# A change to a kernel

A Trainium2 kernel in raw Bass. Each change is traced through the code before it is run; then its result is given, and at the end why.

## The inputs

From the reference program:

~~~python
kernel_name = 'mk_gnn_preln_d4_gnn_r16_1c521f'
~~~

The reference program's inputs, by name, type and shape:

~~~text
x: float32 [3125, 256]
src: int32 [103125]
dst: int32 [103125]
edge_attr_18: float32 [103125, 18]
edge_attr_64: float32 [103125, 64]
edge_type_8: int32 [103125]
edge_weight: float32 [103125]
L0_gnn_Wqkv: float32 [256, 512]
L0_gnn_bqkv: float32 [512]
L0_gnn_Wk_rpe: float32 [18, 128]
L0_gnn_bk_rpe: float32 [128]
L0_gnn_Wq_rpe: float32 [18, 128]
L0_gnn_bq_rpe: float32 [128]
L1_gnn_Wq: float32 [256, 256]
L1_gnn_bq: float32 [256]
L1_gnn_Wk: float32 [256, 256]
L1_gnn_bk: float32 [256]
L1_gnn_Wv: float32 [256, 256]
L1_gnn_bv: float32 [256]
L1_gnn_We: float32 [64, 32]
L1_gnn_be: float32 [32]
L1_gnn_Wo: float32 [256, 256]
L1_gnn_bo: float32 [256]
L1_gnn_ln1_g: float32 [256]
L1_gnn_ln1_b: float32 [256]
L1_gnn_ln2_g: float32 [256]
L1_gnn_ln2_b: float32 [256]
L1_gnn_W1: float32 [256, 1024]
L1_gnn_b1: float32 [1024]
L1_gnn_W2: float32 [1024, 256]
L1_gnn_b2: float32 [256]
L1_gnn_alpha: float32 [1]
L1_gnn_beta: float32 [1]
L2_gnn_weight: float32 [8, 256, 256]
L2_gnn_gamma: float32 [256]
L2_gnn_beta: float32 [256]
L3_gnn_W: float32 [256, 256]
L3_gnn_attn_l: float32 [4, 64]
L3_gnn_attn_r: float32 [4, 64]
L3_gnn_bias: float32 [256]
~~~

## The kernel

This version passes the check below. Parts that the changes do not touch are left out, as marked.

~~~python
from contextlib import ExitStack, contextmanager
import concourse.bass as bass
from concourse import mybir
F32 = mybir.dt.float32
BF16 = mybir.dt.bfloat16
I32 = mybir.dt.int32
ALU = mybir.AluOpType
ACT = mybir.ActivationFunctionType
AX_X = mybir.AxisListType.X
P = 128
N, DIM, E = 3125, 256, 103125
BN = P - 2
NB = -(-N // BN)
# ... lines 14 to 22 left out
PAIRS = G // 2
# ... lines 24 to 39 left out
LN_EPS = 1e-5
class Order:
    def __init__(self, label, attrs, width, **words):
        self.label, self.attrs, self.width, self.words = label, attrs, width, words
class Layer:
    def __init__(self, kind, heads, order, q_width, koff):
        self.kind, self.heads, self.order = kind, heads, order
        self.q_width, self.koff = q_width, koff
        self.msg_width = DIM + heads
        self.out_width = DIM + 2 * heads
@contextmanager
def phase(nc, label):
    sems = []
    with ExitStack() as ctx:
        class Ph:
            @staticmethod
            def sbuf(name, shape, dt=F32):
                return ctx.enter_context(nc.sbuf_tensor(f"{label}_{name}", shape, dt))
            @staticmethod
            def sem(name):
                s = nc.alloc_semaphore(f"{label}_{name}")
                sems.append(s)
                return s
            @staticmethod
            def block():
                return nc.Block()
        yield Ph
        nc.clear_and_free_semaphores(sems)
        nc.all_engine_barrier()
def bc(ap, n):
    return ap.unsqueeze(len(ap.shape)).to_broadcast([*ap.shape, n])
def repeated(eng, count):
    yield 0
    with eng.Fori(1, count) as step:
        yield step
def build_constants(nc, C):
    with phase(nc, "const") as ph:
        pool_step = ph.sem("pool_step")
        with ph.block() as block:
            @block.gpsimd
            def _(pool):
                n = [0]
                def link(ins):
                    n[0] += 1
                    ins.then_inc(pool_step, 1)
                    pool.wait_ge(pool_step, n[0])
                for ident in (C.ident, C.ident_b):
                    link(pool.memset(ident[:], 0.0))
                    link(pool.affine_select(out=ident[:], in_=ident[:], compare_op=ALU.not_equal, fill=1.0,
                                            base=0, pattern=[[-1, P]], channel_multiplier=1))
                for tri, sign in ((C.lower, 1), (C.upper, -1)):
                    link(pool.memset(tri[:], 1.0))
                    link(pool.affine_select(out=tri[:], in_=tri[:], compare_op=ALU.is_gt, fill=0.0,
                                            base=0, pattern=[[-sign, P]], channel_multiplier=sign))
                link(pool.memset(C.to_next[:], 0.0))
                link(pool.affine_select(out=C.to_next[:], in_=C.to_next[:], compare_op=ALU.not_equal, fill=1.0,
                                        base=1, pattern=[[-1, P]], channel_multiplier=1))
                link(pool.affine_select(out=C.to_next[:], in_=C.to_next[:], compare_op=ALU.not_equal, fill=-1.0,
                                        base=0, pattern=[[-1, P]], channel_multiplier=1))
                link(pool.memset(C.ones[:], 1.0))
                link(pool.memset(C.zeros_b[:], 0.0))
                link(pool.iota(C.iota_i[:], pattern=[[1, P]], base=0, channel_multiplier=0))
                link(pool.tensor_copy(C.iota[:], C.iota_i[:]))
                link(pool.tensor_copy(C.iota_b[:], C.iota[:]))
                for odd in range(2):
                    link(pool.tensor_copy(C.columns[:, odd, :], C.iota[:]))
                for i in range(2):
                    link(pool.memset(C.columns[:, 1, BN + i:BN + i + 1], float(BN + 1 - i)))
                link(pool.iota(C.iota_i[:, 0:1], pattern=[[0, 1]], base=0, channel_multiplier=-1))
                link(pool.tensor_copy(C.minus_p[:], C.iota_i[:, 0:1]))
                link(pool.memset(C.far_blank[:, 0:DIM + MOST_HEADS], 0.0))
                link(pool.memset(C.far_blank[:, DIM + MOST_HEADS:DIM + 2 * MOST_HEADS], -BIG))
                for order in C.orders:
                    link(pool.memset(order.blank[:], 0.0))
                    for word, value in (("seg", BLANK_SEG), ("lo", BLANK_LO)):
                        link(pool.memset(order.blank[:, :, order.words[word]:order.words[word] + 1], value))
class EdgeKeys:
    def __init__(self, order, key, other):
        self.order, self.key, self.other = order, key, other
def sort_all(nc, C, A, x, by_src, by_dst, projected, kv0, q0):
# ... lines 120 to 126 stand in the diff
    FA = A["edge_attr_64"].shape[1]
    HALF = G // 2
    KV = kv0.shape[1]
    QW = q0.shape[2]
    QSCALE = 8 ** -0.5
    def at(j, b):
        return lambda k, o: j * (ROUND * k) + (b * k + o)
    def turn_of(j, b):
        return j * (ROUND // 2) + b // 2
    def opening(j, b, n):
        return isinstance(j, int) and j * ROUND + b < n
    def steps(eng, body):
        for j in repeated(eng, ROUNDS):
            for b in range(ROUND):
                body(j, b, (j, b + 1) if b + 1 < ROUND else (j + 1, 0), False)
        body(ROUNDS, 0, None, True)
    def fill_blank(eng, order):
        eng.dma_start(order.rec[0:EP].rearrange("(s p c) w -> p s (c w)", p=P, c=G),
                      order.blank[:].rearrange("p c w -> p (c w)").unsqueeze(1).to_broadcast([P, STEPS, G * order.width])
                      ).then_inc(order.blanked, 16)
    def rows_main(dram):
        return dram[0:MAIN * P, :].rearrange("(p j) a -> p j a", j=MAIN)
    def rows_rest(dram):
        return dram[MAIN * P:MAIN * P + RCOL * P, :].rearrange("(g p) a -> p g a", p=P)
    with phase(nc, "sort") as ph:
        src_i, dst_i, type_i = (ph.sbuf(name, [P, TI], I32) for name in ("src_i", "dst_i", "type_i"))
        weight = ph.sbuf("weight", [P, TI])
        rel_i = ph.sbuf("rel_i", [P, TI], I32)
        hi_i = ph.sbuf("hi_i", [P, TI], I32)
        lo_i = ph.sbuf("lo_i", [P, TI], I32)
        keys_of = (EdgeKeys(by_src, src_i, dst_i), EdgeKeys(by_dst, dst_i, src_i))
        for K in keys_of:
            name = K.order.label
            K.hi_b, K.lo_b = ph.sbuf(f"{name}_hi", [P, TI], BF16), ph.sbuf(f"{name}_lo", [P, TI], BF16)
            K.seg = ph.sbuf(f"{name}_seg", [P, TI])
            K.rec = ph.sbuf(f"{name}_rec", [P, ROUND, G, K.order.width])
            K.seg_prev, K.seg_head = ph.sbuf(f"{name}_prev", [P, TB]), ph.sbuf(f"{name}_head", [P, TB])
        hot_hi = ph.sbuf("hot_hi", [P, 2, HALF, P, 2], BF16)
        hot_lo = ph.sbuf("hot_lo", [P, 2, HALF, P, 2], BF16)
        hot_hi_t = ph.sbuf("hot_hi_t", [P, 2, G, P])
        hist = ph.sbuf("hist", [NB, P])
        cum = ph.sbuf("cum", [NB, P])
        full_i = ph.sbuf("full_i", [NB, 2], I32)
        room = ph.sbuf("room", [NB, 1])
        before_row = ph.sbuf("before_row", [NB, 1])
        end_row = ph.sbuf("end_row", [NB, 1])
        duo_i = ph.sbuf("duo_i", [NB, T // 2], I32)
        duo_f = ph.sbuf("duo_f", [NB, T // 2])
        behind = ph.sbuf("behind", [NB, T // 2])
        duo_at = ph.sbuf("duo_at", [1, T // 2])
        duo_hi = ph.sbuf("duo_hi", [1, STEPS])
        duo_lo = ph.sbuf("duo_lo", [1, STEPS])
        starts = ph.sbuf("starts", [NB, P])
        table = ph.sbuf("table", [P, 2, P])
        junk = ph.sbuf("junk", [P, G, 3 * P], BF16)
        earlier = ph.sbuf("earlier", [P, 2, P], BF16)
        base = ph.sbuf("base", [P, 2, G])
        rank = ph.sbuf("rank", [P, 2, G])
        pos_i = ph.sbuf("pos_i", [P, ROUND, G], I32)
        key_cur = ph.sbuf("key_cur", [P, 2, G])
        halves = ph.sbuf("halves", [P, 2, G, 2], BF16)
        ident_hi = ph.sbuf("ident_hi", [P, P], BF16)
        next_hi = ph.sbuf("next_hi", [P, 2, HALF, NB, 2], BF16)
        next_lo = ph.sbuf("next_lo", [P, 2, HALF, P, 2], BF16)
        round_hi = ph.sbuf("round_hi", [P, 2, ROUND, HALF, NB, 2], BF16)
        round_lo = ph.sbuf("round_lo", [P, 2, ROUND, HALF, P, 2], BF16)
        iota_twice = ph.sbuf("iota_twice", [P, P, 2], BF16)
        feat = ph.sbuf("feat", [P, ROUND, G, FA])
        feat_t = ph.sbuf("feat_t", [P, 2, HALF, P])
        feat_out = ph.sbuf("feat_out", [P, 2, G, H])
        duo_w = ph.sbuf("duo_w", [P, 2 * H])
        stats = ph.sbuf("stats", [P, 6])
        moments = ph.sbuf("moments", [P, 2])
        root = ph.sbuf("root", [P, 3])
        shift = ph.sbuf("shift", [P, 1])
        cur = ph.sbuf("cur", [P, DIM])
        cur_t = ph.sbuf("cur_t", [P, 2, P])
        qkv_w = ph.sbuf("qkv_w", [P, 2, QW + KV])
        qkv_b = ph.sbuf("qkv_b", [P, QW + KV])
        kv_row = ph.sbuf("kv_row", [P, KV])
# ... lines 207 to 282 left out
        def lay_out(dve, O, counts, done):
            dve.wait_ge(sums, 4 * done + 1)
            link(dve, dve.tensor_copy(hist[:], counts))
            link(dve, dve.tensor_tensor_scan(cum[:], C.ones[0:NB, :], hist[:], 0.0, ALU.mult, ALU.add))
            link(dve, dve.tensor_scalar(full_i[:, 0:1], cum[:, P - 1:P], float(DUO - 1), None, ALU.add))
            link(dve, dve.tensor_scalar(full_i[:, 1:2], full_i[:, 0:1], 8, None, ALU.arith_shift_right))
            dve.tensor_scalar(room[:], full_i[:, 1:2], float(DUO), None, ALU.mult).then_inc(starts_ready, 1)
            dve.wait_ge(starts_ready, 3 * done + 1)
            dve.wait_ge(sums, 4 * done + 2)
            link(dve, dve.tensor_copy(before_row[:], ps[0:NB, 1, 0:1]))
            dve.scalar_tensor_tensor(out=starts[:], in0=cum[:], scalar=before_row[:], in1=hist[:],
                                     op0=ALU.add, op1=ALU.subtract).then_inc(starts_ready, 1)
            link(dve, dve.tensor_tensor(end_row[:], before_row[:], room[:], ALU.add))
            dve.tensor_scalar(behind[:], duo_f[:], end_row[:], None, ALU.is_ge).then_inc(starts_ready, 1)
            dve.wait_ge(sums, 4 * done + 4)
            dve.tensor_scalar(O.has_edges[:], ps[:, 2, 0:NB], 0.0, None, ALU.is_gt)
            link(dve, dve.tensor_scalar(duo_at[:], ps[0:1, 3, 0:T // 2], float(NB - 1), None, ALU.min))
            duo = duo_at[:].rearrange("o (s m) -> o m s", m=PAIRS)
            link(dve, dve.scalar_tensor_tensor(out=duo_hi[:], in0=duo[:, 3], scalar=32.0, in1=duo[:, 2], op0=ALU.mult, op1=ALU.add))
            link(dve, dve.scalar_tensor_tensor(out=duo_lo[:], in0=duo[:, 1], scalar=32.0, in1=duo[:, 0], op0=ALU.mult, op1=ALU.add))
            dve.scalar_tensor_tensor(out=O.duo_block[:], in0=duo_hi[:], scalar=1024.0, in1=duo_lo[:], op0=ALU.mult, op1=ALU.add)
# ... lines 304 to 309 left out
        with ph.block() as block:
# ... lines 311 to 316 left out
            def _(dve):
# ... lines 318 to 338 left out
                lay_out(dve, by_src, ps[0:NB, 0, 0:P], 0)
# ... lines 340 to 348 left out
            def _(pe):
                pe.matmul(ps[0:NB, 0, 0:P], C.zeros_b[:, 0:NB], C.zeros_b[:], start=True, stop=False,
                          skip_group_check=True)
                def count(ready, r, steps_in):
                    pe.wait_ge(hist_ready, ready)
                    for b in range(steps_in):
                        for c in range(G):
                            last = pe.matmul(ps[0:NB, 0, 0:P], round_hi[:, r, b, c // 2, :, c % 2], round_lo[:, r, b, c // 2, :, c % 2],
                                             start=False, stop=False, skip_group_check=True)
# ... lines 358 to 363 left out
                pe.matmul(ps[0:NB, 0, 0:P], C.zeros_b[:, 0:NB], C.zeros_b[:], start=False, stop=True,
                          skip_group_check=True).then_inc(sums, 1)
                lay_out_sums(pe, 0)
        def scatter(K, attr_dram, words, beside):
# ... lines 368 to 387 left out
            with ph.block() as block:
                @block.sync
                def _(sp):
                    def body(j, b, ahead, tail):
# ... lines 392 to 402 left out
                        beside.sync(sp, j, b, tail)
                    steps(sp, body)
                    beside.sync_end(sp)
                @block.gpsimd
                def _(pool):
                    pool.wait_ge(O.blanked, 16)
                    def body(j, b, ahead, tail):
                        pool.wait_ge(words_ready, at(j, b)(1, 1))
                        pool.wait_ge(attrs_in[b // 2], j * 16 + (32 if tail else 16))
                        for d in range(PAIRS):
                            pool.wait_ge(pos_ready, at(j, b)(PAIRS, d + 1))
# ... lines 414 to 417 left out
                    steps(pool, body)
                    for b in range(ROUND):
                        pool.wait_ge(scattered[b], (ROUNDS + (b == 0)) * P)
                @block.scalar
                def _(act):
                    act.copy(table[0:NB, 0, :], starts[:]).then_inc(table_ready, 1)
                    beside.scalar_start(act)
                    def keys(j, b):
                        u, cols = b % 2, bass.ds(at(j, b)(G, 0), G)
                        act.copy(key_cur[:, u, :], K.key[:, cols])
                        act.copy(halves[:, u, :, 0], K.hi_b[:, cols])
                        act.copy(halves[:, u, :, 1], K.lo_b[:, cols]).then_inc(seg_ready, 1)
                    def turn(j, b, h):
                        act.wait_ge(turned, at(j, b)(2, h + 1))
                        act.copy(hot_hi_t[0:NB, b % 2, 4 * h:4 * h + 4, :], ps[0:NB, 0, :].rearrange("k (c e) -> k c e", c=4)
                                 ).then_inc(turned_copied, 1)
                    def record_words(j, b):
                        cols = bass.ds(at(j, b)(G, 0), G)
                        act.wait_ge(scattered[b], j * P)
                        act.sem_inc(words_begun, 1)
                        for w, src, whole in words:
                            last = act.copy((reci if whole else rec)[:, b, :, O.words[w]], src[:, cols])
                        last.then_inc(words_ready, 1)
                    keys(0, 0)
                    turn(0, 0, 0)
                    turn(0, 0, 1)
                    record_words(0, 0)
                    def body(j, b, ahead, tail):
                        n = at(j, b)
                        for d in range(PAIRS):
                            act.wait_ge(table_moved, n(PAIRS, d + 1))
                            act.wait_ge(looked_up, n(G, 2 * d))
                            act.copy(table[0:NB, (d + 1) % 2, :], ps[0:NB, TABLE, 0:P]).then_inc(table_ready, 1)
                            if ahead and d == 0:
                                if not opening(j, b, 1):
                                    act.wait_ge(pos_ready, n(PAIRS, 0))
                                keys(*ahead)
                            if ahead and d in (1, 2):
                                turn(*ahead, d - 1)
                            beside.scalar(act, j, b, d, tail)
                        if ahead:
                            record_words(*ahead)
                    steps(act, body)
                    beside.scalar_end(act)
                @block.vector
                def _(dve):
                    def one_hots(j, b):
                        position_ones(dve, K, hot_hi[:, b % 2, :, 0:NB, :], hot_lo[:, b % 2], bass.ds(at(j, b)(G, 0), G), hot_ready)
                    one_hots(0, 0)
                    def positions(j, b, d):
                        n, u, pair = at(j, b), b % 2, slice(2 * d, 2 * d + 2)
                        if d == 0:
                            dve.wait_ge(scattered[b], j * P)
                        dve.wait_ge(ranked, n(2, d // 2 + 1))
                        for i in range(2):
                            dve.wait_ge(row_used[i], n(4, d + 1))
                        dve.tensor_tensor(pos_i[:, b, pair], base[:, u, pair], rank[:, u, pair], ALU.add).then_inc(pos_ready, 1)
                    def body(j, b, ahead, tail):
                        n, u = at(j, b), b % 2
                        for h in range(2):
                            dve.wait_ge(keys_ready, n(2, h + 1))
                            for c in range(4 * h, 4 * h + 4):
                                first, mates = (0, P) if c % 2 else (1, 0)
                                end = P * (c % 4) + P
                                last = dve.scalar_tensor_tensor(out=junk[:, c, 0:P + mates].rearrange("p (t e) -> p t e", e=P),
                                                                in0=ps[:, 4 + h, end - P - mates:end].rearrange("p (t e) -> p t e", e=P),
                                                                scalar=key_cur[:, u, c:c + 1], in1=earlier[:, first:2, :],
                                                                op0=ALU.is_equal, op1=ALU.mult, accum_out=rank[:, u, c:c + 1])
                            last.then_inc(ranked, 1)
                            for c in range(4 * h, 4 * h + 4):
                                dve.wait_ge(looked_up, n(G, c + 1))
                                dve.scalar_tensor_tensor(out=junk[:, c, 2 * P:3 * P], in0=ps[:, 2 + c % 2, 0:P], scalar=1.0,
                                                         in1=hot_lo[:, u, c // 2, :, c % 2], op0=ALU.mult, op1=ALU.mult,
                                                         accum_out=base[:, u, c:c + 1]).then_inc(row_used[c % 2], 1)
                                if c % 4 >= 2:
                                    positions(j, b, c // 4 * 2 + c % 4 - 2)
                                if c == 1 and ahead:
                                    one_hots(*ahead)
                        beside.vector(dve, j, b, tail)
                    steps(dve, body)
# ... lines 498 to 504 stand in the diff
                    def turn(j, b, h):
                        pe.wait_ge(hot_ready, at(j, b)(2, 2))
                        if not opening(j, b, 1) or h:
                            pe.wait_ge(turned_copied, at(j, b)(2, h))
                        for c in range(4):
                            last = pe.matmul(ps[:, 0, P * c:P * c + P], hot_hi[:, b % 2, 2 * h + c // 2, :, c % 2], C.ident_b[:],
                                             start=True, stop=True)
                        last.then_inc(turned, 1)
                    def keys(j, b, h, first=False):
                        pe.wait_ge(seg_ready, at(j, b)(1, 1))
                        if not first:
                            pe.wait_ge(ranked, at(j, b)(2, h) - 1)
                        for c in range(4):
                            for i, rows in enumerate((ident_hi, C.ident_b)):
                                last = pe.matmul(ps[:, 4 + h, P * c:P * c + P], halves[:, b % 2, 4 * h + c, i:i + 1].to_broadcast([P, P]),
                                                 rows[:], start=(i == 0), stop=(i == 1))
                        last.then_inc(keys_ready, 1)
                    turn(0, 0, 0)
                    turn(0, 0, 1)
                    keys(0, 0, 0, True)
                    keys(0, 0, 1, True)
                    def body(j, b, ahead, tail):
                        n, u = at(j, b), b % 2
# ... lines 528 to 535 stand in the diff
                            last.then_inc(table_moved, 1)
                            for c in (2 * d, 2 * d + 1):
                                pe.wait_ge(row_used[c % 2], n(4, c // 2))
                                pe.matmul(ps[:, 2 + c % 2, 0:P], hot_hi_t[:, u, c, :], table[:, d % 2, :],
                                          start=True, stop=True).then_inc(looked_up, 1)
                            if ahead and d in (1, 2):
                                turn(*ahead, d - 1)
# ... lines 543 to 548 stand in the diff
        next_ready = ph.sem("next_ready")
        next_used = ph.sem("next_used")
        class FirstPass:
            @staticmethod
            def sync(sp, j, b, tail):
                if not opening(j, b, ROUND):
                    sp.wait_ge(feat_turned, at(j, b)(1, 1) - ROUND)
                if not tail:
                    sp.dma_start(feat[:, b], rows_main(feat_dram)[:, bass.ds(at(j, b)(G, 0), G), :]).then_inc(feat_in[b], 16)
                else:
                    sp.dma_start(feat[:, b, 0:RCOL, :], rows_rest(feat_dram)).then_inc(feat_in[b], 16)
                    sp.dma_start(feat[0:RLAST, b, RCOL, :], feat_dram[E - RLAST:E, :]).then_inc(feat_last, 16)
            @staticmethod
            def sync_end(sp):
                pass
            @staticmethod
            def vector(dve, j, b, tail):
                u = b % 2
                if not opening(j, b, 2):
                    dve.wait_ge(next_used, at(j, b)(1, 0) - 1)
                position_ones(dve, keys_of[1], next_hi[:, u], next_lo[:, u], bass.ds(at(j, b)(G, 0), G), next_ready)
            @staticmethod
            def vector_end(dve):
                pass
            @staticmethod
            def tensor_start(pe):
                pe.wait_ge(duo_in, 32)
# ... lines 576 to 582 stand in the diff
            def tensor_count(cls, pe, j, b):
                if opening(j, b, 1):
                    return
                pe.wait_ge(next_ready, at(j, b)(2, 0))
                cls.count(pe, (b + 1) % 2, range(G)).then_inc(next_used, 1)
            @staticmethod
            def multiply(pe, j, b):
                pe.wait_ge(feat_taken, at(j, b)(1, 1))
                for i in range(HALF):
                    last = pe.matmul(ps[:, SPARE, 2 * H * i:2 * H * i + 2 * H], feat_t[:, b % 2, i, :], duo_w[:], start=True, stop=True)
                last.then_inc(feat_made, 1)
            @classmethod
            def tensor(cls, pe, j, b, d, tail):
                if d == 0 and not opening(j, b, 1):
                    cls.multiply(pe, *((j, b - 1) if b else (j - 1, ROUND - 1)))
                if d == 2:
                    if tail:
                        pe.wait_ge(feat_last, 16)
                    pe.wait_ge(feat_in[b], j * 16 + 16)
                    if not opening(j, b, 1):
                        pe.wait_ge(feat_staged, at(j, b)(1, 0))
                    for i in range(HALF):
                        last = pe.transpose(ps[:, SPARE, P * i:P * i + P], feat[:, b, 2 * i:2 * i + 2, :].rearrange("p c a -> p (c a)"),
                                            C.ident[:])
                    last.then_inc(feat_turned, 1)
            @classmethod
            def tensor_end(cls, pe):
# ... lines 610 to 616 stand in the diff
                fill_blank(act, by_dst)
            @staticmethod
            def stage(act, j, b):
                act.wait_ge(feat_made, at(j, b)(1, 1))
                act.wait_ge(feat_stored[b % 2], turn_of(j, b) * 16)
                act.copy(feat_out[:, b % 2], ps[:, SPARE, 0:HALF * 2 * H].rearrange("p (c w) -> p c w", c=G)).then_inc(feat_staged, 1)
            @classmethod
            def scalar(cls, act, j, b, d, tail):
                last = None if opening(j, b, 1) else ((j, b - 1) if b else (j - 1, ROUND - 1))
                if d == 1 and last:
                    cls.stage(act, *last)
                if d == 2 and last:
                    act.wait_ge(feat_staged, at(*last)(1, 1))
                    act.dma_start(rows_main(projected)[:, bass.ds(at(*last)(G, 0), G), :], feat_out[:, last[1] % 2]
                                  ).then_inc(feat_stored[last[1] % 2], 16)
                if d == 3:
                    act.wait_ge(feat_turned, at(j, b)(1, 1))
                    act.copy(feat_t[:, b % 2], ps[:, SPARE, :].rearrange("p (i e) -> p i e", i=HALF)).then_inc(feat_taken, 1)
            @classmethod
            def scalar_end(cls, act):
                cls.stage(act, ROUNDS, 0)
                act.wait_ge(feat_staged, ISTEPS)
                act.dma_start(rows_rest(projected), feat_out[:, 0, 0:RCOL, :]).then_inc(feat_stored[0], 16)
                act.dma_start(projected[E - RLAST:E, :], feat_out[0:RLAST, 0, RCOL, :]).then_inc(feat_stored[0], 16)
                act.wait_ge(feat_stored[0], (ISTEPS // 2 + 2) * 16)
                act.wait_ge(feat_stored[1], ISTEPS // 2 * 16)
                for heads, far in C.far_tables:
                    lead = MOST_HEADS - heads
                    act.dma_start(far[0:FAR_ROWS].rearrange("(p c) w -> p c w", p=P),
                                  C.far_blank[:, lead:lead + DIM + 2 * heads].unsqueeze(1).to_broadcast([P, FAR_ROWS // P, DIM + 2 * heads])
                                  ).then_inc(C.far_blanked, 16)
        scatter(keys_of[0], A["edge_attr_18"], [("seg", keys_of[0].seg, False), ("lo", keys_of[0].lo_b, False), ("idx", dst_i, True)], FirstPass)
# ... lines 649 to 655 stand in the diff
            @block.tensor
            def _(pe):
                lay_out_sums(pe, 1)
        moments_ready = ph.sem("moments_ready")
        moments_begun = ph.sem("moments_begun")
        root_done = ph.sem("root_done")
        shift_ready = ph.sem("shift_ready")
        cur_ready = ph.sem("cur_ready")
        cur_turned = ph.sem("cur_turned")
        cur_copied = ph.sem("cur_copied")
        qkv_done = ph.sem("qkv_done")
        qkv_staged = ph.sem("qkv_staged")
        kv_stored = ph.sem("kv_stored")
        stores_begun = ph.sem("stores_begun")
        class SecondPass:
            @staticmethod
            def store(sp, j):
                sp.wait_ge(qkv_staged, j * 2 + 2)
                sp.sem_inc(stores_begun, 1)
                sp.dma_start(kv0[bass.ds(j * BN, BN), :], kv_row[0:BN, :]).then_inc(kv_stored, 16)
            @classmethod
            def sync(cls, sp, j, b, tail):
                if b == 1 and not opening(j, b, ROUND):
                    cls.store(sp, j - 1)
            @classmethod
            def sync_end(cls, sp):
                cls.store(sp, ROUNDS - 1)
                sp.wait_ge(kv_stored, ROUNDS * 16)
            @staticmethod
            def vector(dve, j, b, tail):
                if tail:
                    return
                if b == 0:
                    block_x = x[:, bass.ds(j, 1), :].rearrange("p o w -> p (o w)")
                    dve.bn_stats(out=stats[:], in_=block_x).then_inc(moments_ready, 1)
                    dve.wait_ge(moments_ready, j * 3 + 1)
                    dve.sem_inc(moments_begun, 1)
                    dve.bn_aggr(out=moments[:], in_=stats[:]).then_inc(moments_ready, 1)
                    dve.wait_ge(moments_ready, j * 3 + 2)
                    dve.tensor_scalar(root[:, 0:1], moments[:, 1:2], LN_EPS, None, ALU.add).then_inc(moments_ready, 1)
                if b == 1:
                    dve.wait_ge(root_done, j + 1)
                    dve.reciprocal(root[:, 2:3], root[:, 1:2]).then_inc(shift_ready, 1)
                    dve.wait_ge(shift_ready, j * 2 + 1)
                    dve.scalar_tensor_tensor(out=shift[:], in0=moments[:, 0:1], scalar=-1.0, in1=root[:, 2:3],
                                             op0=ALU.mult, op1=ALU.mult).then_inc(shift_ready, 1)
                if b == 3:
                    dve.wait_ge(qkv_done, j + 1)
                    dve.wait_ge(kv_stored, j * 16)
                    dve.scalar_tensor_tensor(out=q0[:, bass.ds(j, 1), :].rearrange("p o w -> p (o w)"), in0=ps[:, SPARE, 0:QW], scalar=QSCALE,
                                             in1=qkv_b[:, 0:QW], op0=ALU.mult, op1=ALU.add).then_inc(qkv_staged, 1)
                    dve.tensor_tensor(kv_row[:], ps[:, SPARE, QW:QW + KV], qkv_b[:, QW:QW + KV], ALU.add).then_inc(qkv_staged, 1)
            @staticmethod
            def vector_end(dve):
                pass
            @staticmethod
            def tensor_start(pe):
                pass
            @staticmethod
            def tensor_count(pe, j, b):
                pass
            @staticmethod
            def tensor(pe, j, b, d, tail):
                if tail or b != 2:
                    return
                if d == 0:
                    pe.wait_ge(cur_ready, j + 1)
                    pe.wait_ge(qkv_staged, j * 2)
                    for k in range(2):
                        last = pe.transpose(ps[:, SPARE, P * k:P * k + P], cur[:, P * k:P * k + P], C.ident[:])
                    last.then_inc(cur_turned, 1)
                if d == 2:
                    pe.wait_ge(cur_copied, j + 1)
                    for k in range(2):
                        last = pe.matmul(ps[:, SPARE, 0:QW + KV], cur_t[:, k, :], qkv_w[:, k, :], start=(k == 0), stop=(k == 1))
                    last.then_inc(qkv_done, 1)
            @staticmethod
            def tensor_end(pe):
                pass
            @staticmethod
# ... lines 736 to 738 left out
            def scalar(act, j, b, d, tail):
# ... lines 740 to 748 left out
                if b == 2 and d == 1:
                    act.wait_ge(cur_turned, j + 1)
                    act.copy(cur_t[:], ps[:, SPARE, 0:2 * P].rearrange("p (k e) -> p k e", k=2)).then_inc(cur_copied, 1)
# ... lines 752 to 759 left out
        with ph.block() as block:
            @block.sync
            def _(sp):
                with nc.allow_non_contiguous_dma(reason="one word per tile"):
                    for i, K in enumerate(keys_of):
                        O = K.order
# ... lines 766 to 793 left out
def make_constants(nc, ctx):
    def sb(name, shape, dt=F32):
        return ctx.enter_context(nc.sbuf_tensor(name, shape, dt))
    C = Consts()
    C.psum = ctx.enter_context(nc.psum_tensor("banks", [P, 8, 512], F32))
    C.ident, C.ident_b = sb("ident", [P, P]), sb("ident_b", [P, P], BF16)
    C.lower, C.upper = sb("lower", [P, P]), sb("upper", [P, P])
    C.ones, C.to_next = sb("ones", [P, P]), sb("to_next", [P, P])
    C.zeros_b = sb("zeros_b", [P, P], BF16)
    C.iota, C.iota_i, C.iota_b = sb("iota", [P, P]), sb("iota_i", [P, P], I32), sb("iota_b", [P, P], BF16)
    C.columns, C.minus_p = sb("columns", [P, 2, P]), sb("minus_p", [P, 1])
    C.far_blank = sb("far_blank", [P, DIM + 2 * MOST_HEADS])
    C.far_blanked = nc.alloc_semaphore("far_blanked")
    return C
def make_order(nc, ctx, label, attrs, width, **words):
    def sb(name, shape, dt=F32):
        return ctx.enter_context(nc.sbuf_tensor(f"{label}_{name}", shape, dt))
    O = Order(label, attrs, width, **words)
    O.rec = nc.dram_tensor(f"{label}_records", (EP, width), F32, kind="Internal").ap()
# ... lines 813 to 816 left out
    O.blanked = nc.alloc_semaphore(f"{label}_blanked")
    return O
def blocks_of(eng, O, j, b, bufs):
    word = eng.value_load(O.duo_block[0:1, bass.ds(j * bufs + b, 1)])
    return [((word >> (5 * m)) & 31).with_bounds(min_val=0, max_val=NB - 1) for m in range(PAIRS)]
def edge_layer(nc, C, L, label, tab, q, acc, weights):
    kind, H, O, koff = L.kind, L.heads, L.order, L.koff
    MW, OW, ps = L.msg_width, L.out_width, C.psum
# ... lines 825 to 830 left out
    DU = PAIRS if kind < 3 else 1
# ... lines 832 to 870 left out
    with phase(nc, label) as ph:
# ... lines 872 to 890 left out
        pair_sums = ph.sbuf("pair_sums", [P, HELD, PAIRS, OW])
# ... lines 892 to 934 left out
        with ph.block() as block:
# ... lines 936 to 957 left out
            def _(pool):
                if kind == 0:
                    pool.memset(w_attr[:], 0.0).then_inc(cleared, 1)
                def body(j, b):
                    r = b % BUFS
                    pool.wait_ge(rec_in[b // LOAD], j * 16 + 16)
                    for c in range(G):
                        if c % 4 == 0:
                            if not first_steps(j, b, BUFS):
                                pool.wait_ge(summed, at(j, b)(PAIRS, c // 2 + 2) - BUFS * PAIRS)
# ... lines 968 to 973 left out
            def _(pe):
# ... lines 975 to 1007 left out
                def expand(j, b, pairs):
# ... lines 1009 to 1018 left out
                    for m in pairs:
                        bank = BANKS[(PAIRS * b + m) % 3]
                        out = ps[:, bank, :].rearrange("p (c w) -> p c w", c=2)
                        rows = q[:, bass.ds(blocks[m], 1), :].rearrange("p o w -> p (o w)")
                        if not (isinstance(j, int) and j == 0 and PAIRS * b + m < 3):
                            pe.wait_ge(edges_used, n(PAIRS, m) - 2)
                        pe.wait_ge(hot_t_ready, n(2, m // 2 + 1))
                        if kind == 0:
                            pe.wait_ge(front_copied, n(1, 1))
                            u = 2 * (m % 2)
                            pe.matmul(ps[:, bank, :], attr_t[:, b % 2, m // 2, :], w_attr[:, u:u + 2, :].rearrange("k c w -> k (c w)"),
                                      start=True, stop=False, skip_group_check=True)
                        for c in range(2):
                            last = pe.matmul(out[:, c, 2 * P - QW:2 * P], hot_t[:, b % 2, 2 * m + c, :], rows, start=(kind == 1),
                                             stop=(kind == 1 or c == 1), skip_group_check=True)
# ... lines 1034 to 1056 left out
                def sums(j, b, h):
# ... lines 1058 to 1061 left out
                    for m in (2 * h, 2 * h + 1):
                        if not (first_steps(j, b, 1) and m < 2):
                            pe.wait_ge(sums_copied, n(PAIRS, m) - 1)
# ... lines 1065 to 1069 left out
                def with_past(j, b, m):
                    n = at(j, b)
                    block = blocks_of(pe, O, j, b, UNROLL)[m]
                    if not (first_steps(j, b, 1) and m == 0):
                        pe.wait_ge(acc_kept, n(PAIRS, m))
# ... lines 1075 to 1136 left out
            def _(act):
# ... lines 1138 to 1164 left out
                def one_hot(j, b, between=None):
# ... lines 1166 to 1172 left out
                    if not first_steps(j, b, 2):
                        act.wait_ge(summed, n(PAIRS, 0) - PAIRS)
# ... lines 1175 to 1183 left out
                def move_sums(j, b, pairs):
# ... lines 1185 to 1188 left out
                    for m in pairs:
                        act.wait_ge(summed, n(PAIRS, m + 1))
# ... lines 1191 to 1195 left out
                        if not first_steps(j, b, 1):
                            act.wait_ge(added, n(PAIRS, m) - (PAIRS - 1))
                        act.copy(pair_sums[:, b % HELD, m, :], ps[:, 6 + m % 2, 0:OW]).then_inc(sums_copied, 1)
                    if PAIRS - 1 in pairs and (b % HELD == HELD - 1 or b == size(j) - 1):
                        held = b % HELD + 1
                        act.wait_ge(sums_copied, n(PAIRS, PAIRS))
                        act.dma_start(ends_rows[:, bass.ds(at(j, b + 1 - held)(PAIRS, 0), held * PAIRS), :],
# ... lines 1203 to 1246 left out
            def _(dve):
# ... lines 1248 to 1271 left out
                def scan(j, b, beside):
# ... lines 1273 to 1278 left out
                    if beside:
                        tie(*beside)
# ... lines 1281 to 1283 left out
                    if beside:
                        place(*beside)
# ... lines 1286 to 1290 left out
                def add_sums(j, b, blocks, m):
                    n = at(j, b)
                    dve.wait_ge(sums_copied, n(PAIRS, m + 1))
                    if not (first_steps(j, b, 1) and m == 0):
                        dve.wait_ge(added, n(PAIRS, m))
# ... lines 1296 to 1306 left out
                def bank_of(b, m):
                    return ps[:, BANKS[(PAIRS * b + m) % 3], :].rearrange("p (c w) -> p c w", c=2)
                def key_half(j, b, h):
# ... lines 1310 to 1315 left out
                    if kind == 0:
                        for m in (2 * h, 2 * h + 1):
                            k2 = kv[:, r, 2 * m:2 * m + 2, 0:QW]
                            dve.wait_ge(at_edges, n(PAIRS, m + 1))
# ... lines 1320 to 1325 left out
                def multiply_half(j, b, h):
                    n, r = at(j, b), b % BUFS
                    for m in (2 * h, 2 * h + 1):
                        k2 = kv[:, r, 2 * m:2 * m + 2, 0:QW]
                        dve.wait_ge(keyed, n(keyed_links, m + 1 if kind == 0 else h + 1))
                        dve.wait_ge(at_edges, n(PAIRS, m + 1))
                        by = bank_of(b, m)[:, :, QW:2 * QW] if kind == 0 else bank_of(b, m)
                        dve.tensor_tensor(k2, by, k2, ALU.mult).then_inc(edges_used, 1)
                def finish_scores(j, b, between):
# ... lines 1335 to 1345 left out
                    dve.wait_ge(edges_used, n(PAIRS, PAIRS))
# ... lines 1347 to 1401 left out
def relation_sums(nc, C, O, label, tab, acc):
# ... lines 1403 to 1405 left out
    ps = C.psum
# ... lines 1407 to 1410 left out
    IOTA = 7
# ... lines 1412 to 1427 left out
    with phase(nc, label) as ph:
# ... lines 1429 to 1439 left out
        with ph.block() as block:
# ... lines 1441 to 1466 left out
            def _(pe):
                def body(j, b, ahead):
                    n = at(j, b)
                    if not opening(j, b, SETS):
                        pe.wait_ge(added, n(PAIRS, 0) - (SETS - 1) * PAIRS)
                    pe.wait_ge(hot_ready, n(1, 1))
                    for m in range(PAIRS):
# ... lines 1474 to 1481 left out
            def _(dve):
                dve.tensor_copy(ps[:, IOTA, 0:P], C.iota[:]).then_inc(cleared, 1)
                dve.wait_ge(cleared, 1)
                def one_hot(j, b):
# ... lines 1486 to 1488 left out
                    dve.tensor_tensor(hot[:, b % SETS], ps[:, IOTA, 0:P].unsqueeze(1).to_broadcast([P, G, P]), bc(rec[:, b, :, lo], P),
# ... lines 1490 to 1494 left out
                def body(j, b, ahead):
# ... lines 1496 to 1505 left out
                    for m in range(PAIRS):
                        if not (opening(j, b, 1) and m == 0):
                            dve.wait_ge(added, n(PAIRS, m))
# ... lines 1509 to 1577 left out
        pool.indirect_dma_start(S.far_dram, bass.IndirectOffsetOnAxis(ap=S.row_i[:, k:k + 1], axis=0), S.sums[:, k, :], None
                                ).then_inc(S.far_out, 16)
# ... lines 1580 to 1627 left out
def group_join(dve, L, S, home, g, done, extra=0):
# ... lines 1629 to 1654 left out
def split_parts(nc, C, L, ph, S, beside=Alone):
    H, O, MW, OW, ps = L.heads, L.order, L.msg_width, L.out_width, C.psum
    dh = DIM // H
    with ph.block() as block:
        @block.gpsimd
        def _(pool):
# ... lines 1661 to 1665 left out
            beside.gpsimd(pool)
        @block.sync
        def _(sp):
# ... lines 1669 to 1672 left out
            beside.sync(sp)
            load_parts(sp, S)
        @block.tensor
        def _(pe):
# ... lines 1677 to 1685 left out
            beside.tensor(pe)
        @block.scalar
        def _(act):
# ... lines 1689 to 1693 left out
            beside.scalar(act)
        @block.vector
        def _(dve):
# ... lines 1697 to 1731 left out
            beside.vector(dve)
# ... lines 1733 to 1747 left out
        last = dve.bn_aggr(out=M.moments[:, b, :], in_=M.stats[:, b, :])
# ... lines 1749 to 1761 left out
    ps, O = C.psum, L.order
# ... lines 1763 to 1766 left out
        S = Parts(ph, L, far_dram)
# ... lines 1768 to 1968 left out
    ps, O = C.psum, L.order
# ... lines 1970 to 1979 left out
        S = Parts(ph, L, far_dram)
# ... lines 1981 to 2296 left out
    ps = C.psum
# ... lines 2298 to 2502 left out
def combine(nc, C, L, label, far_dram, home, target, bias_dram, out):
    O = L.order
    with phase(nc, label) as ph:
        S = Parts(ph, L, far_dram)
# ... lines 2507 to 2545 left out
def build(nc, A, out):
    with ExitStack() as ctx:
        C = make_constants(nc, ctx)
        by_src = make_order(nc, ctx, "by_src", 18, 24, one=18, seg=19, lo=20, idx=21)
        by_dst = make_order(nc, ctx, "by_dst", 32, 40, seg=32, lo=33, idx=34, rel=35, weight=36)
        C.orders = (by_src, by_dst)
# ... lines 2552 to 2555 left out
        C.ends = table("ends", TB * P, DIM + 2 * MOST_HEADS)
        C.far_tables = [(heads, table(f"far{i}", FAR_ROWS + TB * P, DIM + 2 * heads))
                        for i, heads in enumerate((16, 8, A["L3_gnn_attn_l"].shape[0]))]
# ... lines 2559 to 2562 left out
        with nc.sbuf_tensor("acc0", [P, NB, L.out_width], F32) as acc:
            with nc.sbuf_tensor("q0", [P, NB, P], F32) as q:
                sort_all(nc, C, A, x, by_src, by_dst, table("edge_projected", E, 32), kv0, q)
# ... lines 2566 to 2572 left out
        L = Layer(1, H1, by_dst, DIM, DIM)
# ... lines 2574 to 2582 left out
        L = Layer(3, H3, by_dst, H3, H3)
        with nc.sbuf_tensor("right3", [P, NB, H3], F32) as right:
            with nc.sbuf_tensor("agg2", [P, NB, DIM], F32) as agg:
                relation_sums(nc, C, by_dst, "edges2", rel, agg)
# ... lines 2587 to 2612 left out
~~~

## The check

Each version is built for the chip and then run in the instruction-level simulator with its race detector on. The run must end, and the outputs must be finite and agree with the reference within bounds. A version can fail by a data race, a semaphore race, a deadlock, NaN or inf, wrong values, a read of memory that it has not written, or a refusal by the build. The simulator fills memory that was never written with NaN and refuses most reads of bytes that still belong to an earlier tile.

## Change 1, to the kernel above

~~~diff
--- before.py
+++ after.py
@@ -120,7 +120,7 @@
     ps = C.psum
     ROUND = 4
     ROUNDS = ISTEPS // ROUND
-    IOTA, SPARE, TABLE = 7, 1, 6
+    COUNT, SPARE, TABLE = 7, 1, 6
     PAIRS_OF_ROUNDS = ISTEPS // (2 * ROUND)
     LAST_ROUND = ISTEPS - PAIRS_OF_ROUNDS * 2 * ROUND
     H = projected.shape[1]
@@ -498,7 +498,7 @@
                     beside.vector_end(dve)
                 @block.tensor
                 def _(pe):
-                    pe.matmul(ps[:, TABLE, P:2 * P], C.zeros_b[:], C.zeros_b[:], start=True, stop=False, skip_group_check=True)
+                    pe.matmul(ps[:, COUNT, 0:P], C.zeros_b[:], C.zeros_b[:], start=True, stop=False, skip_group_check=True)
                     pe.matmul(ps[:, TABLE, 0:P], C.zeros_b[:], C.zeros_b[:], start=True, stop=False, skip_group_check=True)
                     pe.matmul(ps[0:NB, TABLE, 0:P], C.ident[0:NB, 0:NB], starts[:], start=False, stop=False, skip_group_check=True)
                     beside.tensor_start(pe)
@@ -528,8 +528,6 @@
                         pe.wait_ge(turned_copied, n(2, 2))
                         for d in range(PAIRS):
                             pe.wait_ge(table_ready, n(PAIRS, d + 1))
-                            if d == 0:
-                                beside.tensor_count(pe, j, b)
                             for c in (2 * d, 2 * d + 1):
                                 last = pe.matmul(ps[:, TABLE, 0:P], hot_hi[:, u, c // 2, :, c % 2], hot_lo[:, u, c // 2, :, c % 2],
                                                  start=False, stop=False, skip_group_check=True)
@@ -543,6 +541,7 @@
                             if ahead and d in (2, 3):
                                 keys(*ahead, d - 2)
                             beside.tensor(pe, j, b, d, tail)
+                        beside.tensor_count(pe, j, b)
                     steps(pe, body)
                     pe.wait_ge(table_ready, PAIRS * ISTEPS + 1)
                     beside.tensor_end(pe)
@@ -576,7 +575,7 @@
             @staticmethod
             def count(pe, u, tiles):
                 for c in tiles:
-                    last = pe.matmul(ps[0:NB, TABLE, P:2 * P], next_hi[:, u, c // 2, :, c % 2], next_lo[:, u, c // 2, :, c % 2],
+                    last = pe.matmul(ps[0:NB, COUNT, 0:P], next_hi[:, u, c // 2, :, c % 2], next_lo[:, u, c // 2, :, c % 2],
                                      start=False, stop=False, skip_group_check=True)
                 return last
             @classmethod
@@ -610,7 +609,7 @@
                 cls.multiply(pe, ROUNDS, 0)
                 pe.wait_ge(next_ready, 2 * ISTEPS)
                 cls.count(pe, (ISTEPS + 1) % 2, range(G))
-                pe.matmul(ps[0:NB, TABLE, P:2 * P], C.zeros_b[:, 0:NB], C.zeros_b[:], start=False, stop=True,
+                pe.matmul(ps[0:NB, COUNT, 0:P], C.zeros_b[:, 0:NB], C.zeros_b[:], start=False, stop=True,
                           skip_group_check=True).then_inc(sums, 1)
             @staticmethod
             def scalar_start(act):
@@ -649,7 +648,7 @@
         with ph.block() as block:
             @block.vector
             def _(dve):
-                lay_out(dve, by_dst, ps[0:NB, TABLE, P:2 * P], 1)
+                lay_out(dve, by_dst, ps[0:NB, COUNT, 0:P], 1)
                 dve.wait_ge(weights_in, 32)
                 dve.wait_ge(x_in, 32)
                 dve.tensor_scalar(qkv_b[:, 0:QW], qkv_b[:, 0:QW], QSCALE, None, ALU.mult)
~~~

### Trace

1. The hunks, in diff order.
 - The name `IOTA` (7) in `sort_all` becomes `COUNT`; `SPARE` stays 1 and `TABLE` stays 6.
 - The opening zero matmul of each `scatter` moves from bank 6 columns 128:256 to bank 7 columns 0:128.
 - The call `beside.tensor_count(pe, j, b)` leaves the `d == 0` trip of the pair loop.
 - The same call reappears after the pair loop, once per step.
 - `FirstPass.count` writes `ps[0:NB, COUNT, 0:P]`.
 - The closing matmul of `FirstPass.tensor_end` goes to bank 7, still with `.then_inc(sums, 1)`.
 - `lay_out(dve, by_dst, ...)` reads its counts from bank 7.

2. Does anything still need `IOTA` inside `sort_all`? No printed line of `sort_all` uses it after the rename. The uses of `IOTA` in `relation_sums` belong to that function's own `IOTA = 7`. One-hots in the sort are built through `position_ones`, whose body is left out; an SBUF `iota_twice` of bf16 is allocated in the same phase. No printed line contradicts the rename.

3. Is bank 7 free during the sort phase? The printed accesses are these:
 - bank 0 for the first histogram and for `turn`;
 - bank 1 for `SPARE`;
 - banks 2 and 3 through `ps[:, 2 + c % 2, 0:P]`;
 - banks 4 and 5 through `ps[:, 4 + h, ...]`;
 - bank 6 for `TABLE`.

 `lay_out` reads banks 1, 2 and 3 for its later sums. No printed line of the phase touches bank 7. The body of `lay_out_sums` is left out, but its printed readers stay in banks 1 to 3.

4. Written bits of bank 7. The opening matmul has `start=True`, output `ps[:, COUNT, 0:P]`, and zeros as operands. The Trainium skill's PSUM page says that such a matmul clears the bits of the whole bank on the quadrants it writes, then overwrites and sets the bits of its columns. All 128 partitions and columns 0:128 hold 0 with bits set. `count` then runs with `start=False` on partitions 0:NB, where NB = ceil(3125/126) = 25, and adds to zero. The region is 512 bytes, within one bank of 2 KiB, and fp32 output is legal for TensorE.

5. Does bank 6 lose something by the removal? `ps[:, TABLE, 0:P]` has its own `start=True` matmul, so columns 0:128 are zeroed and their bits set, then `starts` is added. Columns 128:256 no longer have a writer, and the diff removes the printed accesses to `TABLE, P:2 * P`: `count`, the closing matmul and the `lay_out` argument. The ACT copy reads only `ps[0:NB, TABLE, 0:P]`. In the old code the second `start=True` cleared the bits of columns 128:256 too; in the new code the two accumulators have separate banks, so neither clear reaches the other.

6. Bank collision from the new position. The old call ran right after `pe.wait_ge(table_ready, n(PAIRS, d + 1))` with d = 0, when ACT had finished copying bank 6. At the end of a step, after `last.then_inc(table_moved, 1)` for d = 3, ACT can be reading bank 6 for the next table. Would the moved count collide with that copy? `count` now writes bank 7, and the copy reads bank 6; the PSUM page says accesses on different banks are clean. No printed engine reads bank 7 until `lay_out`. The move therefore needs the bank change, and has it.

7. Buffers by hand, with s = 4j + b. `tensor_count` at step s waits `next_ready >= 2s` and reads half `(b + 1) % 2`, which is the parity of s - 1.
 - s = 0: `opening(0, 0, 1)` is true, so it returns.
 - s = 1: waits 2, reads half 0, the one-hots DVE made at step 0; `next_used` becomes 1.
 - s = 2: waits 4, reads half 1; `next_used` becomes 2.
 - DVE at s = 0 and 1 skips its wait. At s = 2 it waits `next_used >= 1` and overwrites half 0, whose reader was PE's count at s = 1.
 - DVE at s = 3 waits 2 and overwrites half 1, whose reader was PE's count at s = 2.
 - A middle trip, j = 5, b = 0, s = 20: PE waits 40 and reads half 1 (step 19); DVE waits 19, which is PE's count at s = 19 of step 18, half 0, and writes half 0.

 So the numbers match the data. The increment sits on the last of eight matmuls, and the TensorE page says matmuls complete in program order, so the one increment covers all eight reads. The two increments per `position_ones` are in a left-out body, but the waits `at(j, b)(2, 0)` and `2 * ISTEPS` are unchanged.

8. Does the later call close a cycle? DVE at the end of step s needs PE's end of step s - 1. PE's end of step s needs DVE's end of step s - 1, and within step s it needs `hot_ready` for s + 1 (issued by DVE at c = 1) and `ranked` and `row_used` of step s, all issued before DVE reaches `beside.vector` of step s. Does PE need anything DVE issues after its end-of-step wait at s in order to finish s - 1? For step s - 1 the look-ahead needs `hot_ready` of s, made by DVE during s - 1, and `keys(*ahead, h)` needs `ranked` up to step s - 1. Both precede DVE's end of s - 1. The dependencies always point to earlier work, so no cycle forms.

 ACT and SP do not wait on `next_used` in printed lines. ACT's next-step waits are on `table_moved` and `looked_up`, whose increments are issued before the moved call. PE's delay at the call ends when DVE finishes the previous step, which needs no later PE work.

9. The last trips. `steps` ends with `body(ROUNDS, 0, None, True)`; the sequence has 4·ROUNDS + 1 steps, which agrees with `pe.wait_ge(next_ready, 2 * ISTEPS)` as the final total. At the tail s = 4·ROUNDS, PE waits 2s and counts step s - 1 from half 1. `tensor_end` then counts half `(ISTEPS + 1) % 2` = 0, since ISTEPS is odd; that is the tail's one-hots. Every step's eight tiles are counted once. The final zero matmul adds nothing and raises `sums`; matmul order puts it after all the counts.

10. The reader and the second scatter. `lay_out` waits `sums >= 4 * 1 + 1 = 5`: four from the first `lay_out_sums` scheme and the fifth from `tensor_end`. DVE then copies bank 7, with PE finished there. The second `scatter` again opens with `start=True` on bank 7; would that wipe counts still needed? `lay_out` has copied them to `hist`, and the later waits `sums` 6 to 8 from PE depend on values derived from `hist`, so PE's next opening matmul follows that read. `SecondPass.tensor_count` is `pass`, so bank 7 then stays zero and unread in that pass.

11. Later users of bank 7. `edge_layer` copies sums from `ps[:, 6 + m % 2, 0:OW]`, and `relation_sums` has DVE write `ps[:, IOTA, 0:P]` before its printed read. Both follow the phase's `nc.all_engine_barrier()`. An unclosed zero group there resembles the one left in bank 6; for `IOTA`, DVE writes are independent of the bits. No failure follows.

12. Weighing. The riskiest new access is the count matmul at the end of a step while ACT may be copying the table. The line that closes it is `last = pe.matmul(ps[0:NB, COUNT, 0:P], ...)`, which places it in a bank nobody else uses at that time. The reuse of `next_hi` and `next_lo` is closed by `dve.wait_ge(next_used, at(j, b)(1, 0) - 1)`. What remains is a left-out use of `IOTA` or of bank 7, which no printed line shows. The forecast is that the version passes.

Verdict before the run: it passes the check (chance of passing: 89 in 100).

### Result

The version passed the check. It also gave the right result on a Trainium2 chip.

## Why change 1 passed

A near version failed with a data race:

~~~text
PsumBankConflict: PSUM bank conflict (core 0): Activation READ(banks) and the earlier PE WRITE(banks) both use PSUM bank 6, partitions 0-31, and nothing orders them: the earlier instruction is PE instruction #939 and engine Activation is only synchronized with PE instructions through #922.
Prior Instruction I-2356 :  PE Matmult out=[dt.float32@banks_set+3200:[[4096, 25], [1, 128]]] in=[dt.bfloat16@sort_next_lo_set+768:[[2048, 128], [2, 128]], dt.bfloat16@sort_next_hi_set+150:[[400, 128], [2, 25]]] start_tensor_calc=False stop_tensor_calc=False tile_size=(128, 32) tile_position=(0, 0) 
[cut]
~~~

From that version to this one (the hunks that bear on the fault; 3 others are left out):

~~~diff
--- before.py
+++ after.py
@@ -121,5 +121,5 @@
     ROUND = 4
     ROUNDS = ISTEPS // ROUND
-    IOTA, SPARE, TABLE = 7, 1, 6
+    COUNT, SPARE, TABLE = 7, 1, 6
     PAIRS_OF_ROUNDS = ISTEPS // (2 * ROUND)
     LAST_ROUND = ISTEPS - PAIRS_OF_ROUNDS * 2 * ROUND
@@ -542,6 +542,5 @@
                                 keys(*ahead, d - 2)
                             beside.tensor(pe, j, b, d, tail)
-                            if d == PAIRS - 1:
-                                beside.tensor_count(pe, j, b)
+                        beside.tensor_count(pe, j, b)
                     steps(pe, body)
                     pe.wait_ge(table_ready, PAIRS * ISTEPS + 1)
@@ -577,5 +576,5 @@
             def count(pe, u, tiles):
                 for c in tiles:
-                    last = pe.matmul(ps[0:NB, TABLE, P:2 * P], next_hi[:, u, c // 2, :, c % 2], next_lo[:, u, c // 2, :, c % 2],
+                    last = pe.matmul(ps[0:NB, COUNT, 0:P], next_hi[:, u, c // 2, :, c % 2], next_lo[:, u, c // 2, :, c % 2],
                                      start=False, stop=False, skip_group_check=True)
                 return last
~~~

The easiest break is a bank conflict between `FirstPass.count` and the Scalar engine's table copy. At the end of a step PE has already issued `last.then_inc(table_moved, 1)` for d = 3. That lets `act.copy(table[0:NB, (d + 1) % 2, :], ps[0:NB, TABLE, 0:P])` read bank 6 while PE goes on to the count.

In the passing kernel before the change, the count also wrote bank 6, but at `d == 0`. There it ran after `pe.wait_ge(table_ready, n(PAIRS, d + 1))`, so the earlier copy was done, and before the next `table_moved`.

The near version ran the count at the end of the step but kept bank 6. Its message shows the write at element 3200 = 6·512 + 128, 25 partitions, with `next_hi` and `next_lo` operands: a count matmul (offsets 150 and 768 give u = 0, c = 6). Activation was synchronized only through PE #922, and the write is #939. The read is likely that `table` copy; the message prints only `READ(banks)`.

The columns were disjoint. The rule that two engines conflict per bank and quadrant comes from the Trainium skill's PSUM page and agrees with the message. `ps[0:NB, COUNT, 0:P]`, with `COUNT` = 7, removes the shared bank; both versions issue the call at the same point.

The trace in hindsight. The forecast was right. Step 6 decided it, and names the conflict that the near version's run shows.

Step 8 is false in "whose increments are issued before the moved call": ACT's next-step wait for d = 0 needs `table_moved` of the next step, which PE issues after the call. No cycle follows, because the call waits only for DVE's previous step.

Step 10 is false in "four from the first `lay_out_sums` scheme": the first `sums` increment is the printed closing matmul before `lay_out_sums(pe, 0)`, so at most three come from it.

Steps 3, 10 and 12 rested partly on left-out lines. The result settles the doubts about another user of `IOTA` and about bank 7 in this simulated run; the chip run gave the right result separately.

To carry over. When PE work on a shared PSUM bank moves past the increment that releases another engine's read of that bank, check that its output lies in another bank or quadrant, or that PE first waits for that read, as at `pe.wait_ge(table_ready, n(PAIRS, d + 1))`; separate columns do not suffice.
